# A change to a kernel

A Trainium2 kernel in Tile for eight cores. Each change is traced through the code before it is run; then its result is given, and at the end why.

## The inputs

From the reference program:

~~~python
kernel_name = 'mk_macaron_d1_jaxref_r8_a52be8'
_drawn_inputs = setup_float32
def setup_float32(seed: int=0):
    np.random.seed(seed)
    _w = jnp.asarray
    def _L0_attn_setup():
        import jax, jax.numpy as jnp
        import numpy as np
        E = 256
        H = 3
        key = jax.random.key(0)
        ks = jax.random.split(key, 6)
        B, N = (4, 256)
        x = jax.random.normal(ks[0], (B, N, E), dtype=jnp.float32)
        Wq = jax.random.normal(ks[1], (H, E, E), dtype=jnp.float32) * 0.02
        Wk = jax.random.normal(ks[2], (H, E, E), dtype=jnp.float32) * 0.02
        Wv = jax.random.normal(ks[3], (H, E, E), dtype=jnp.float32) * 0.02
        fc_w = jax.random.normal(ks[4], (E, E), dtype=jnp.float32) * 0.02
        fc_b = jax.random.normal(ks[5], (E,), dtype=jnp.float32) * 0.02
        return {'x': x, 'Wq': Wq, 'Wk': Wk, 'Wv': Wv, 'fc_w': fc_w, 'fc_b': fc_b}
    _L0_attn_in = _L0_attn_setup()
    def _L0_ffn_setup():
        import jax, jax.numpy as jnp
        import numpy as np
        B, S, H = (1, 128, 256)
        F = 128
        E = 16
        K = 2
        NS = 1
        ROUTE_SCALE = 1.0
        key = jax.random.key(0)
        ks = jax.random.split(key, 8)
        def w(k, shape, fan_in):
            return jax.random.normal(k, shape, jnp.float32) * fan_in ** (-0.5)
        return {'hidden_states': jax.random.normal(ks[0], (B, S, H), jnp.float32), 'gate_w': w(ks[1], (H, E), H), 'expert_bias': jnp.zeros((E,), jnp.float32), 'shared_gate_w': w(ks[2], (H, F * NS), H), 'shared_up_w': w(ks[3], (H, F * NS), H), 'shared_down_w': w(ks[4], (F * NS, H), F * NS), 'experts_gate_up': w(ks[5], (E, H, 2 * F), H), 'experts_down': w(ks[6], (E, F, H), F)}
    _L0_ffn_in = _L0_ffn_setup()
    _d = {'L0_attn_x': _L0_attn_in['x'], 'L0_attn_Wq': _L0_attn_in['Wq'], 'L0_attn_Wk': _L0_attn_in['Wk'], 'L0_attn_Wv': _L0_attn_in['Wv'], 'L0_attn_fc_w': _L0_attn_in['fc_w'], 'L0_attn_fc_b': _L0_attn_in['fc_b'], 'L0_ffn_gate_w': _L0_ffn_in['gate_w'], 'L0_ffn_expert_bias': _L0_ffn_in['expert_bias'], 'L0_ffn_shared_gate_w': _L0_ffn_in['shared_gate_w'], 'L0_ffn_shared_up_w': _L0_ffn_in['shared_up_w'], 'L0_ffn_shared_down_w': _L0_ffn_in['shared_down_w'], 'L0_ffn_experts_gate_up': _L0_ffn_in['experts_gate_up'], 'L0_ffn_experts_down': _L0_ffn_in['experts_down']}
    _x0 = _d['L0_attn_x']
    _d['L0_attn_x'] = jax.random.normal(jax.random.fold_in(jax.random.key(0), 1), (4, 512, 256), dtype=_x0.dtype)
    del _x0
    return _d
def setup_float32(seed=0):
    import zlib
    import numpy as np
    out = dict(_drawn_inputs(seed))
    spreads = {'L0_ffn_expert_bias': (0.0, 0.1)}
    factors = {'L0_attn_Wq': 8.0,
     'L0_attn_Wk': 8.0,
     'L0_attn_Wv': 6.719,
     'L0_attn_fc_w': 7.094,
     'L0_attn_fc_b': 4.942}
    for name, (base, spread) in spreads.items():
        noise = np.random.default_rng([zlib.crc32(name.encode()), seed]).standard_normal(out[name].shape)
        drawn = base * np.exp(spread * noise) if base else spread * noise
        out[name] = jnp.asarray(drawn.astype(out[name].dtype))
    for name, factor in factors.items():
        out[name] = (out[name] * factor).astype(out[name].dtype)
    return out
def setup_inputs():
    return {k: jnp.asarray(v).astype(jnp.bfloat16) for k, v in setup_float32(0).items()}
~~~

## The kernel

This version passes the check below.

~~~python
import concourse.bass as bass
import concourse.tile as tile
from concourse import mybir
from concourse.masks import make_identity
from concourse.libnrt import PhysicalAddress, logical_to_physical_core_id, get_dma_mask_from_physical
BF = mybir.dt.bfloat16
F32 = mybir.dt.float32
I32 = mybir.dt.int32
AF = mybir.ActivationFunctionType
ALU = mybir.AluOpType
AX = mybir.AxisListType
POOL = mybir.EngineType.Pool
SP = mybir.EngineType.SP
NE = 16
NH = 3
LN_SET = "natural_log_exp_and_others"
SILU_SET = "silu_and_others"
PR = {
    "cb1": [31.65, 63.48], "B": [-63.93], "u1": [9.75, 57.25], "wg": [-1.9], "dn": [-3.01], "ln2": [12.15, 55.87], "M": [83.68, -151.56],
    "Z": [85.94, 82.37], "Ze": [-164.71, -55.52], "S": [76.16, -3.24], "mx": [81.55, 36.13], "ex": [-64.43, 783.13], "rc": [87.56, 3.33],
    "V": [17.77, 1171.76], "vv": [97.18, 783.63], "AV": [3.16, -73.85], "ev": [-73.88, -59.58], "AVo": [1195.58, 136.22], "x2": [129.21, 101.67],
    "ln3": [21.65, 59.71], "rt2": [22.15, 20.88], "xt": [1157.03, 1196.08], "hw": [0.36], "he": [0.37], "hn": [0.07],
    "cb2": [-20.06, -8.79], "u2": [1197.97, 21.38],
    "ops": [], "fs": [150.0, 150.0], "dr": [0, 0],
}
LANES = (0x001F, 0x03E0, 0xFC00)
def input_shard_spec():
    return {
        "L0_attn_x": ("core_a", ("core_b", "hbm"), None),
        "L0_attn_Wk": (None, None, "core_b"),
        "L0_attn_Wq": (None, None, "hbm"),
        "L0_attn_Wv": (None, None, "core_b"),
        "L0_attn_fc_w": ("hbm", None),
    }
class Ps:
    def __init__(self, n=1):
        self.n, self.users, self.banks = n, [], None
        self.left, self.last = 0, 0.0
class Op:
    pass
class Scheduler:
    LAT = {"pe": 0.2, "act": 0.16, "dve": 0.14, "pool": 0.1}
    def __init__(self, nbanks):
        self.ops, self.nbanks = [], nbanks
    def op(self, eng, fn, deps=(), prio=0, alloc=(), ps=(), at=0.0):
        o = Op()
        o.alts, o.fn, o.prio, o.at = eng, fn, prio, at
        o.deps = [d if isinstance(d, tuple) else (d, 0.0) for d in deps if d is not None]
        o.alloc = list(alloc)
        o.start = None
        o.idx = len(self.ops)
        o.need = sum(p.n for p in o.alloc)
        o.psums = list(alloc) + list(ps)
        for p in o.psums:
            p.users.append(o)
            p.left += 1
        self.ops.append(o)
        return o
    def after(self, o, dep):
        o.deps.append((dep, 0.0))
    def solve(self):
        for o, d in zip(self.ops, PR["ops"]):
            o.prio += d
        for o in self.ops:
            o.wait = len(o.deps)
            o.outs = []
            o.at_eng = {}
        for o in self.ops:
            for d, x in o.deps:
                d.outs.append((o, x))
        live = [o for o in self.ops if o.wait == 0]
        free = {}
        bank = [(0.0, None)] * self.nbanks
        done = 0
        while done < len(self.ops):
            ts = []
            for t, p in bank:
                if p is None:
                    ts.append(t)
                elif p.left == 0:
                    ts.append(p.last + 0.2)
            ts.sort()
            cand, blocked = [], []
            for o in live:
                need = o.need
                best = None
                for eng, cost, *skew in o.alts:
                    s = max(o.at_eng.get(eng, o.at), free.get(eng, 0.0))
                    if need:
                        if len(ts) < need:
                            blocked.append((o.prio, s))
                            continue
                        if ts[need - 1] > s:
                            blocked.append((o.prio, s))
                            s = ts[need - 1]
                    if best is None or s + cost + sum(skew) < best[3] - 1e-9:
                        best = (s, eng, cost, s + cost + sum(skew))
                if best:
                    cand.append((best[0], o.prio, o.idx, o, best[1], best[2]))
            ok = [c for c in cand if not c[3].need or not any(p < c[1] and r <= c[0] for p, r in blocked)] or cand
            assert ok, "no instruction can be placed"
            t0 = min(c[0] for c in ok)
            first = min((c for c in ok if c[0] <= t0 + 1e-9), key=lambda c: (c[1], c[2]))
            s, _, _, o, eng, cost = min((c for c in ok if c[4] == first[4] and c[0] <= t0 + (0.05 if c[1] >= 10 else 0.2 if c[1] >= 0 else 0.5)), key=lambda c: (c[1], c[2]))
            if eng == "pe" and s < 5.0:
                cost *= 1.6
            o.start, o.end, o.eng = s, s + cost, eng
            free[eng] = s + cost
            for p in o.alloc:
                p.banks = []
                for i in sorted(range(self.nbanks), key=lambda i: bank[i][0] if bank[i][1] is None else (bank[i][1].last + 0.2 if bank[i][1].left == 0 else 1e9)):
                    if len(p.banks) < p.n:
                        p.banks.append(i)
                        bank[i] = (s, p)
            for p in o.psums:
                p.left -= 1
                p.last = max(p.last, o.end)
            live.remove(o)
            done += 1
            for u, x in o.outs:
                u.wait -= 1
                for e, *_ in u.alts:
                    u.at_eng[e] = max(u.at_eng.get(e, u.at), o.end + x + (0.0 if eng == e == "pe" else self.LAT[eng]))
                if u.wait == 0:
                    live.append(u)
        self.ops.sort(key=lambda o: (o.start, o.idx))
        return self.ops
    def fill(self, eng, cost, fn, margin):
        held = [[] for _ in range(self.nbanks)]
        for o in self.ops:
            for p in o.alloc:
                for b in p.banks:
                    held[b].append((o.start - 0.3, max(u.end for u in p.users) + 0.3))
        mine = [o for o in self.ops if o.eng == eng]
        for a, b in zip(mine, mine[1:]):
            n = int((b.start - a.end - margin) / cost)
            free = [k for k in range(self.nbanks) if all(e <= a.end or s >= b.start for s, e in held[k])]
            for i in range(n if free else 0):
                o = Op()
                o.alts, o.prio, o.deps, o.alloc, o.idx, o.eng = [], 999, [], [], a.idx, eng
                o.start = a.end + i * cost
                o.end = o.start + cost
                o.fn = lambda g, k=free[-1]: fn(g, k)
                self.ops.append(o)
        self.ops.sort(key=lambda o: (o.start, o.idx))
def kernel(tc, ins, outs):
    nc = tc.nc
    out = outs[0]
    with (
        tc.sbuf_pool(name="sb", bufs=1) as sb,
        tc.psum_pool(name="pp", bufs=1) as pp,
        tc.manual_schedule(),
    ):
        n_tiles = [0]
        def T(shape, dt=BF, name="t"):
            n_tiles[0] += 1
            return sb.tile(shape, dt, name=f"{name}{n_tiles[0]}")
        banks = [pp.tile([128, 512], F32, name=f"b{i}") for i in range(8)]
        S = Scheduler(8)
        EN = {"pe": nc.tensor, "act": nc.scalar, "dve": nc.vector, "pool": nc.gpsimd}
        def view(p, i=0, dt=F32):
            ap = banks[p.banks[i]][:]
            return ap if dt == F32 else ap.bitcast(dt)
        arr = {}
        clock = [0.97, 0.6]
        def load(dst, src, key, kb):
            nc.sync.dma_start(out=dst, in_=src)
            clock[1] += 0.379
            clock[0] = max(clock[0], clock[1]) + kb / 330.0
            arr[key] = clock[0] + 0.95
        xs = T([128, 2, 256])
        gw = T([128, 2, NE])
        wq, wk, wv = (T([128, NH, 2, 128]) for _ in range(3))
        fcw = T([128, 256])
        gu_w = T([128, NE, 2, 256])
        dn_w = T([128, NE, 256])
        sg_w, su_w = T([128, 2, 128]), T([128, 2, 128])
        sd_w = T([128, 256])
        bias_bf = T([128, NE])
        fcb_bf, fcb2 = T([128, 256]), T([128, 256], F32)
        for t in range(2):
            load(xs[:, t], ins["L0_attn_x"][t], ("x", t), 60)
        nc.scalar.preload_act_table_set(LN_SET)
        def load_gu(e, n):
            load(gu_w[:, e : e + n], ins["L0_ffn_experts_gate_up"][e : e + n].rearrange("e (p k) f -> p e k f", p=128), None, 131 * n)
            for q in range(n):
                arr["gu", e + q] = arr[None]
        def load_dn(e, n):
            load(dn_w[:, e : e + n], ins["L0_ffn_experts_down"][e : e + n].rearrange("e p f -> p e f"), None, 65.5 * n)
            for q in range(n):
                arr["dn", e + q] = arr[None]
        load_gu(0, 2)
        load(sg_w[:], ins["L0_ffn_shared_gate_w"][:, :].rearrange("(p k) f -> p k f", k=2), "sg", 65.5)
        load(gw[:], ins["L0_ffn_gate_w"][:, :].rearrange("(p k) e -> p k e", k=2), "gw", 37)
        load(su_w[:], ins["L0_ffn_shared_up_w"][:, :].rearrange("(p k) f -> p k f", k=2), "su", 65.5)
        load_gu(2, 2)
        load(bias_bf[:], ins["L0_ffn_expert_bias"][:].rearrange("(o e) -> o e", o=1).broadcast_to([128, NE]), "bias", 19)
        load_gu(4, 2)
        load(sd_w[:], ins["L0_ffn_shared_down_w"][:, :], "sd", 65.5)
        load_gu(6, 2)
        load_dn(0, 4)
        load_gu(8, 2)
        load_gu(10, 2)
        load_dn(4, 4)
        load_gu(12, 2)
        load_gu(14, 2)
        load_dn(8, 4)
        load_dn(12, 4)
        for name, w in (("wk", wk), ("wq", wq)):
            load(w[:], ins["L0_attn_W" + name[1]][:, :, :].rearrange("h (p k) e -> p h k e", k=2), name, 196)
        load(fcw[:], ins["L0_attn_fc_w"][:, :], "fcw", 65.5)
        load(wv[:], ins["L0_attn_Wv"][:, :, :].rearrange("h (p k) e -> p h k e", k=2), "wv", 196)
        load(fcb_bf[:], ins["L0_attn_fc_b"][:].rearrange("(o e) -> o e", o=1).broadcast_to([128, 256]), "fcb", 64)
        ident = T([128, 128], name="ident")
        eps = T([128, 1], F32)
        ones = T([128, 128])
        warm = T([128, 256])
        nc.vector.memset(warm[:], 0.0)
        make_identity(nc, ident[:])
        nc.gpsimd.memset(eps[:], 1e-5)
        eps4 = T([128, 1], F32)
        nc.gpsimd.memset(eps4[:], 4e-5)
        ident2 = T([128, 128], name="ident2")
        nc.gpsimd.tensor_scalar(ident2[:], ident[:], 2.0, None, op0=ALU.mult)
        nc.gpsimd.memset(ones[:], 1.0)
        gwh = T([128, 2, NE])
        c4 = T([128, 2, 2, 4, 32])
        tie = T([128, NE], F32)
        bias2, bias_half = T([128, 2, NE], F32), T([128, NE], F32)
        nc.gpsimd.memset(c4[:], 0.0)
        for e in range(NE):
            nc.gpsimd.memset(tie[:, e : e + 1], -e * 2.0**-22)
        o_gwh = S.op([("pool", 0.25)], lambda g: g.tensor_scalar(gwh[:], gw[:], 0.5, None, op0=ALU.mult), prio=0, at=arr["gw"] + 0.1)
        o_bias = [S.op([("pool", 0.17)], lambda g, t=t: g.tensor_tensor(bias2[:, t], tie[:], bias_bf[:], op=ALU.add), prio=1, at=arr["bias"] + 0.1) for t in range(2)]
        o_bh = S.op([("pool", 0.17)], lambda g: g.tensor_scalar(bias_half[:], bias2[:, 0], 0.5, None, op0=ALU.add), [o_bias[0]], prio=170)
        xg = [T([128, 4, 2, 128], name="xg") for t in range(2)]
        rcv = [T([128, 4, 256], name="rcv") for t in range(2)]
        mT = T([128, 2, 2, NH * 128], name="mT")
        bT = T([128, 2, 2, NH * 128], name="bT")
        gath = [T([128, 8, 256], name="gath") for t in range(2)]
        def dve(cost, fn, deps, prio, ps=(), at=0.0):
            return S.op([("dve", cost)], fn, deps, prio, ps=ps, at=at)
        def pol(fn, deps, prio, cost=0.12):
            return S.op([("pool", cost)], fn, deps, prio)
        def act(cost, fn, deps, prio, ps=(), at=0.0):
            return S.op([("act", cost)], fn, deps, prio, ps=ps, at=at)
        def pe(cols, fn, deps, prio, alloc=(), ps=(), at=0.0):
            return S.op([("pe", cols / 1950.0)], fn, deps, prio, alloc=alloc, ps=ps, at=at)
        def evac(dst, src, n, deps, prio, p, mul=None, engs="ad", bf=False):
            extra = 0.09 if mul is not None and not isinstance(mul, float) else 0.0
            alts = []
            if "a" in engs:
                alts.append(("act", 0.055 + n * 0.00083 + extra))
            if "d" in engs:
                alts.append(("dve", (0.065 + n * 0.00052) if bf and mul is None else 0.065 + n * 0.00104 + extra * 0.7, PR["he"][0]))
            def fn(g):
                if g is nc.scalar:
                    g.copy(dst, src()) if mul is None else g.mul(dst, src(), mul)
                else:
                    g.tensor_copy(dst, src()) if mul is None else g.tensor_scalar(dst, src(), mul, None, op0=ALU.mult)
            return S.op(alts, fn, deps, prio, ps=[p])
        def tpose(srcs, dst, deps, prio, engs="ad", at=0.0):
            p = Ps()
            n = len(srcs)
            def fn(g):
                for i, s in enumerate(srcs):
                    g.transpose(view(p, 0, BF)[:, 128 * i : 128 * i + 128], s, ident[:])
            o = pe(128 * n, fn, deps, prio, alloc=[p], at=at)
            return evac(dst, lambda: view(p, 0, BF)[:, 0 : 128 * n].rearrange("p (k n) -> p k n", n=128), 128 * n, [o], prio, p, engs=engs, bf=True)
        def halves(ap):
            return [ap[:, 0:128], ap[:, 128:256]]
        def evenodd(ap):
            v = ap.rearrange("p (n k) -> p k n", k=2)
            return [v[:, 0], v[:, 1]]
        def newton(mv, y, deps, prio):
            ve, nv, tt = T([128, 1], F32), T([128, 1], F32), T([128, 1], F32)
            a = S.op([("dve", 0.07), ("pool", 0.18)], lambda g: g.tensor_scalar(ve[:], mv[:, 1:2], 4e-5, None, op0=ALU.add), deps, prio)
            b = S.op([("dve", 0.07), ("pool", 0.15)], lambda g: g.tensor_scalar(y[:].bitcast(I32), ve[:].bitcast(I32), -0.5, 1597463007.0, op0=ALU.mult, op1=ALU.add), [a], prio)
            c = S.op([("dve", 0.07), ("pool", 0.18)], lambda g: g.tensor_scalar(nv[:], ve[:], -0.5, None, op0=ALU.mult), [a], prio)
            def cube(g):
                if g is nc.vector:
                    g.scalar_tensor_tensor(tt[:], y[:], nv[:], y[:], op0=ALU.mult, op1=ALU.mult)
                else:
                    g.tensor_scalar(tt[:], y[:], y[:], nv[:], op0=ALU.mult, op1=ALU.mult)
            def step(g):
                if g is nc.vector:
                    g.scalar_tensor_tensor(y[:], tt[:], 1.5, y[:], op0=ALU.add, op1=ALU.mult)
                else:
                    g.tensor_scalar(y[:], tt[:], 1.5, y[:], op0=ALU.add, op1=ALU.mult)
            for _ in range(2):
                t = S.op([("dve", 0.13, PR["hn"][0]), ("pool", 0.315)], cube, [b, c], prio)
                b = S.op([("dve", 0.07, PR["hn"][0]), ("pool", 0.235)], step, [t], prio)
            return b
        def layernorm(p, dst, deps, prio, split, table=None):
            st, mv, y, xn = T([128, 6], F32), T([128, 2], F32), T([128, 1], F32), T([128, 256])
            src = lambda: view(p)[:, 0:256]
            a = dve(0.335, lambda g: g.bn_stats(st[:], src()), deps, prio, ps=[p])
            b = dve(0.075, lambda g: g.bn_aggr(mv[:], st[:]), [a], prio)
            if table:
                lv = T([128, 1], F32)
                r = act(0.19, lambda g: g.activation(lv[:], mv[:, 1:2], AF.Ln, bias=eps4[:]), [b, table], prio)
                r = act(0.1, lambda g: g.activation(y[:], lv[:], AF.Exp, scale=-0.5), [r], prio)
            else:
                r = newton(mv, y, [b], prio)
            x = dve(0.452, lambda g: g.tensor_scalar(xn[:], src(), mv[:, 0:1], y[:], op0=ALU.subtract, op1=ALU.mult), [r], prio, ps=[p])
            return tpose(split(xn[:]), dst, [x], prio), x, r
        def select(th, sgn, f, ts, deps, prio):
            sc, sel, w = (T([128, 2, NE], F32) for _ in range(3))
            m8, den, rec = T([128, 2, 8], F32), T([128, 2], F32), T([128, 2], F32)
            sl = slice(ts[0], ts[-1] + 1)
            a = dve(0.08, lambda g: g.tensor_scalar(sc[:, sl], th[:, sl], 0.5 * sgn, 0.5, op0=ALU.mult, op1=ALU.add), deps, prio)
            b = dve(0.1, lambda g: g.tensor_tensor(sel[:, sl], sc[:, sl], bias2[:, sl], op=ALU.add), [a] + o_bias, prio)
            m = [dve(0.085, lambda g, t=t: g.max(m8[:, t], sel[:, t]), [b], prio) for t in ts]
            ws = [
                dve(
                    0.15,
                    lambda g, t=t: g.scalar_tensor_tensor(w[:, t], sel[:, t], m8[:, t, 1:2], sc[:, t], op0=ALU.is_ge, op1=ALU.mult, accum_out=den[:, t : t + 1]),
                    [m[i]],
                    prio,
                )
                for i, t in enumerate(ts)
            ]
            d = dve(0.07, lambda g: g.tensor_scalar(den[:, sl], den[:, sl], 1e-20, None, op0=ALU.add), ws, prio)
            r = dve(0.075, lambda g: g.reciprocal(rec[:, sl], den[:, sl]), [d], prio)
            return [
                dve(
                    0.163,
                    lambda g, t=t: g.tensor_scalar(c4[:, f, t, :, 0:NE], w[:, t].unsqueeze(1).to_broadcast([128, 4, NE]), rec[:, t : t + 1], None, op0=ALU.mult),
                    [r],
                    prio,
                )
                for t in ts
            ]
        def select_raw(th, t, deps, prio):
            sc, sel = T([128, NE], F32), T([128, NE], F32)
            m8, den, rec = T([128, 8], F32), T([128, 1], F32), T([128, 1], F32)
            four = lambda ap: ap.unsqueeze(1).to_broadcast([128, 4, NE])
            a = dve(0.1, lambda g: g.scalar_tensor_tensor(sel[:], th[:], 0.5, bias_half[:], op0=ALU.mult, op1=ALU.add), deps, prio)
            b = dve(0.08, lambda g: g.tensor_scalar(sc[:], th[:], 0.5, 0.5, op0=ALU.mult, op1=ALU.add), deps, prio + 0.01)
            m = dve(0.085, lambda g: g.max(m8[:], sel[:]), [a], prio)
            c = dve(
                0.21,
                lambda g: g.scalar_tensor_tensor(c4[:, 1, t, :, 0:NE], four(sel[:]), m8[:, 1:2], four(sc[:]), op0=ALU.is_ge, op1=ALU.mult, accum_out=den[:]),
                [m, b],
                prio,
            )
            d = dve(0.07, lambda g: g.tensor_scalar(den[:], den[:], 0.5, 2e-20, op0=ALU.mult, op1=ALU.add), [c], 170)
            return c, rec, dve(0.075, lambda g: g.reciprocal(rec[:], den[:]), [d], 170)
        def broadcast_comb(f, t, cB, deps, prio, direct=0, width=4):
            cT = T([128, 1, 128])
            o = tpose([c4[:, f, t].rearrange("p a b -> p (a b)")], cT[:], deps, prio)
            res = []
            for half in range(4 // width):
                p = Ps(width)
                def fn(g, p=p, half=half):
                    for r in range(4):
                        for q in range(width):
                            i = width * half + q
                            g.matmul(
                                view(p, q)[:, 128 * r : 128 * r + 128],
                                ident[32 * i : 32 * i + 16, 36 * i + r : 36 * i + r + 1].to_broadcast([16, 128]),
                                cT[32 * i : 32 * i + 16, 0],
                                start=True,
                                stop=True,
                            )
                m = pe(730, fn, [o], prio + 0.01 * half, alloc=[p])
                for q in range(width):
                    i = width * half + q
                    if width * half + q < direct:
                        res.append((m, p, q))
                    else:
                        res.append(evac(cB[:, 4 * i : 4 * i + 4, t], lambda q=q, p=p: view(p, q).rearrange("p (r n) -> p r n", r=4), 512, [m], prio + 0.002 * i, p))
            return res
        class Unit:
            pass
        def gate_up(kind, e, t, xT_, deps, prio, table):
            u = Unit()
            u.kind, u.e, u.t = kind, e, t
            p = Ps()
            n = u.n = 128 if kind == "s" else 256
            def fn(g):
                ps = view(p).rearrange("p (a n) -> p a n", a=2)
                for half in range(2):
                    if kind == "p":
                        for q in range(2):
                            for k in range(2):
                                g.matmul(ps[:, half, 128 * q : 128 * q + 128], gu_w[:, e + q, k, 128 * half : 128 * half + 128], xT_[:, k], start=k == 0, stop=k == 1)
                    else:
                        for k in range(2):
                            lhs = (su_w if half else sg_w)[:, k] if e < 0 else gu_w[:, e, k, 128 * half : 128 * half + 128]
                            g.matmul(ps[:, half, 0:n], lhs, xT_[:, k], start=k == 0, stop=k == 1)
            at = arr["su"] if e < 0 else arr["gu", e + 1 if kind == "p" else e]
            o = pe(4 * n, fn, deps, prio, alloc=[p], at=at)
            s, u.g = T([128, n]), T([128, n])
            c = 0.065 + n * 0.00106
            o = act(0.055 + n * 0.00083, lambda g: g.activation(s[:], view(p)[:, 0:n], AF.Silu), [o, table], prio, ps=[p])
            u.og = dve(c, lambda g: g.tensor_tensor(u.g[:], s[:], view(p)[:, 256 : 256 + n], op=ALU.mult), [o], prio, ps=[p])
            u.oa = o
            u.h, u.oh, u.prio = u.g, u.og, prio
            return u
        def weigh(u, cB, src):
            u.h = T([128, 256])
            b = src[u.e // 4]
            if isinstance(b, tuple):
                m, p, i = b
                c = 128 * (u.e % 4)
                u.oh = dve(0.336, lambda g: g.tensor_tensor(u.h[:], u.g[:], view(p, i)[:, c : c + 256], op=ALU.mult), [u.og, m], u.prio + PR["wg"][0], ps=[p])
            else:
                u.oh = S.op(
                    [("dve", 0.205, PR["hw"][0]), ("pool", 0.63)],
                    lambda g: g.tensor_tensor(u.h[:].rearrange("p (a b) -> p a b", a=2), u.g[:].rearrange("p (a b) -> p a b", a=2), cB[:, u.e : u.e + 2, u.t], op=ALU.mult),
                    [u.og, b],
                    u.prio + PR["wg"][0],
                )
        def down(u, acc, deps, first, last, alloc=False, base=None):
            def fn(g):
                a = view(acc)[:, 0:256]
                if base is not None:
                    g.matmul(a, ident2[:], base, start=True, stop=False)
                if u.kind == "p":
                    for q in range(2):
                        g.matmul(a, u.h[:, 128 * q : 128 * q + 128], dn_w[:, u.e + q], start=first and base is None and q == 0, stop=last and q == 1)
                else:
                    g.matmul(a, u.h[:], sd_w[:], start=first and base is None, stop=last, skip_group_check=last)
            at = arr["sd"] if u.e < 0 else arr["dn", u.e + 1]
            n = (512 if u.kind == "p" else 256) + (256 if base is not None else 0)
            return pe(n, fn, [u.oh, *deps], u.prio + PR["dn"][0], alloc=[acc] if alloc else [], ps=[] if alloc else [acc], at=at)
        def chain_down(units, acc, base=None):
            prev = None
            for i, u in enumerate(units):
                prev = down(u, acc, [prev], i == 0, i == len(units) - 1, i == 0, base if i == 0 else None)
            return prev
        with tc.collective(
            replica_groups=[list(range(8))],
            shared_outs=[xg[0][:], xg[1][:], rcv[0][:], rcv[1][:], gath[0][:], gath[1][:], mT[:], bT[:]],
            sems=9,
        ) as cc:
            def send_group(dst, srcs, s):
                for arm in tc.SwitchCoreId([POOL], n=256):
                    par = arm.node_id_4 & 1
                    lg = arm.logical % 128
                    ts = []
                    for j in range(1, 4):
                        ph = PhysicalAddress.from_phys(logical_to_physical_core_id(lg ^ j, par, trn_type="TRN2"))
                        ts.append(bass.RemoteDMATransfer(dma_engine_mask=LANES[j - 1], src=srcs[j - 1], dst=bass.Dst(dst[:, j], rid=ph.rid, pnc=ph.pnc, write_sem=cc.sems[s].sem)))
                    cc.remote_dma_fused(ts, local_sem=cc.sems[8])
                cc.wait_inc(cc.sems[s], 16, acquire=[dst[:, 1:4]])
            def send_block(dst, src, s):
                for arm in tc.SwitchCoreId([POOL], n=256):
                    par = arm.node_id_4 & 1
                    lg = arm.logical % 128
                    q = lg % 4
                    to = [PhysicalAddress.from_phys(logical_to_physical_core_id(lg ^ j, par, trn_type="TRN2")) for j in range(4)]
                    d = dst[:, q // 2, q % 2]
                    cc.remote_dma_fused(
                        [bass.RemoteDMATransfer(dma_engine_mask=0xFFFF, src=src, dsts=[bass.Dst(d, rid=ph.rid, pnc=ph.pnc, write_sem=cc.sems[s].sem) for ph in to])],
                        local_sem=cc.sems[8],
                    )
                cc.wait_inc(cc.sems[s], 64, acquire=[dst[:]])
            sent = []
            def send_root(g, src, s, last):
                for arm in tc.SwitchCoreId([POOL], n=256):
                    par = arm.node_id_4 & 1
                    lg = arm.logical % 128
                    r = lg % 8
                    root = PhysicalAddress.from_phys(logical_to_physical_core_id(lg - r, par, trn_type="TRN2"))
                    mask = lambda ph: get_dma_mask_from_physical(ph % 128, root.phys % 128)
                    if r:
                        cc.remote_dma(g[:, r], src, remote_sem=cc.sems[s], pid=root.pnc, routing_id=root.rid, dma_engine_mask=mask(arm.pa.phys), local_sem=cc.sems[8])
                    else:
                        tot = sum(bin(mask(logical_to_physical_core_id(lg + j, par, trn_type="TRN2"))).count("1") for j in range(1, 8))
                        cc.wait_inc(cc.sems[s], tot, acquire=[g[:, 1:8]])
                    if last:
                        own = bin(mask(arm.pa.phys)).count("1") if r else 0
                        cc.wait_inc(cc.sems[8], 6 * 16 + 2 * own, block_collective=True)
            pw = Ps()
            for i in range(8):
                pe(262, lambda g: g.matmul(view(pw)[:, 0:256], warm[:, 0:128], warm[:], start=True, stop=True), [], -10, alloc=[] if i else [pw], ps=[pw] if i else [], at=0.2)
            for i in range(5):
                pe(256, lambda g: g.matmul(view(pw)[:, 0:256], warm[:, 0:128], warm[:], start=True, stop=True), [], 60, ps=[pw], at=2.7)
            xT = T([128, 2, 256])
            o_xT = []
            for t in range(2):
                p = Ps()
                o_xT.append(None)
                def fn(g, t=t, p=p):
                    for k in range(2):
                        g.transpose(view(p, 0, BF)[:, 128 * k : 128 * k + 128], evenodd(xs[:, t])[k], ident[:])
                o = pe(256, fn, [], 0, alloc=[p], at=arr["x", t])
                o_xT[t] = evac(xT[:, :, 128 * t : 128 * t + 128], lambda p=p: view(p, 0, BF)[:, 0:256].rearrange("p (k n) -> p k n", n=128), 256, [o], 0, p, engs="d" if t else "a", bf=True)
            st1, mv1, lv1, rs1 = T([128, 2, 6], F32), T([128, 2, 2], F32), T([128, 2], F32), T([128, 2], F32)
            ag = []
            for t in range(2):
                a = dve(0.335, lambda g, t=t: g.bn_stats(st1[:, t], xs[:, t]), [], -1, at=arr["x", t])
                ag.append(dve(0.075, lambda g, t=t: g.bn_aggr(mv1[:, t], st1[:, t]), [a], -1))
            o_rs = []
            for t in range(2):
                a = act(0.19, lambda g, t=t: g.activation(lv1[:, t : t + 1], mv1[:, t, 1:2], AF.Ln, bias=eps[:]), [ag[t]], -1)
                o_rs.append(act(0.1, lambda g, t=t: g.activation(rs1[:, t : t + 1], lv1[:, t : t + 1], AF.Exp, scale=-0.5), [a], -1))
            o_silu1 = act(1.283, lambda g: g.preload_act_table_set(SILU_SET), o_rs, -1)
            xnT1 = T([128, 2, 256])
            o_xn = []
            for t in range(2):
                xn = T([128, 256])
                a = dve(0.256, lambda g, t=t, xn=xn: g.tensor_scalar(xn[:], xs[:, t], mv1[:, t, 0:1], rs1[:, t : t + 1], op0=ALU.subtract, op1=ALU.mult), [o_rs[t]], -1)
                o_xn.append(tpose(evenodd(xn[:]), xnT1[:, :, 128 * t : 128 * t + 128], [a], -1, engs="d"))
            pl = Ps()
            def fn(g):
                lg = view(pl)[:, 0:48].rearrange("p (a e) -> p a e", a=3)
                for k in range(2):
                    g.matmul(lg[:, 2], ones[:], gwh[:, k], start=k == 0, stop=k == 1)
                for t in range(2):
                    for k in range(2):
                        g.matmul(lg[:, t], xT[:, k, 128 * t : 128 * t + 128], gwh[:, k], start=k == 0, stop=k == 1)
            o = pe(150, fn, o_xT + [o_gwh], 0, alloc=[pl])
            cs, nl, th1 = T([128, NE], F32), T([128, 2, NE], F32), T([128, 2, NE], F32)
            a = dve(0.08, lambda g: g.tensor_copy(cs[:], view(pl)[:, 32:48]), [o], 0, ps=[pl])
            o_th = []
            for t in range(2):
                b = dve(0.146, lambda g, t=t: g.scalar_tensor_tensor(nl[:, t], cs[:], mv1[:, t, 0:1], view(pl)[:, 16 * t : 16 * t + 16], op0=ALU.mult, op1=ALU.subtract), [a, ag[t]], 0, ps=[pl])
                o_th.append(act(0.2, lambda g, t=t: g.activation(th1[:, t], nl[:, t], AF.Tanh, scale=rs1[:, t : t + 1]), [b, o_silu1], 0))
            cB1 = T([128, NE, 2, 128], name="cB")
            o_c4 = select(th1, -1.0, 0, [0, 1], o_th, 0)
            o_cB1 = [broadcast_comb(0, t, cB1, [o_c4[t]], PR["cb1"][t], width=4) for t in range(2)]
            def weight_product(dst, wa, rhs, scale, deps, prio, at, sem):
                part = T([128, NH * 128])
                p = Ps()
                def fn(g):
                    for h in range(NH):
                        for k in range(2):
                            g.matmul(view(p)[:, 128 * h : 128 * h + 128], wa[:, h, k], rhs(k, h), start=k == 0, stop=k == 1)
                o = pe(768, fn, deps, prio, alloc=[p], at=at)
                o = evac(part[:], lambda: view(p)[:, 0:384], 384, [o], prio, p, mul=scale)
                return (S.op([("pool", 0.5)], lambda g: send_block(dst, part[:], sem), [o], prio), 2.3)
            o_bT = weight_product(bT, wk, lambda k, h: wq[:, h, k], 1.0 / 16, [], PR["B"][0], arr["wq"], 7)
            us = [[], []]
            KINDS = [("s", -1)] + [("p", e) for e in range(0, NE, 2)]
            o_exp = act(1.283, lambda g: g.preload_act_table_set(LN_SET), [], PR["xt"][0])
            for t in range(2):
                for i, (kind, e) in enumerate(KINDS):
                    u = gate_up(kind, e, t, xnT1[:, :, 128 * t : 128 * t + 128], [o_xn[t]], PR["u1"][t] + 2 * i, o_silu1)
                    if e >= 0:
                        weigh(u, cB1, o_cB1[t])
                    S.after(o_exp, u.oa)
                    us[t].append(u)
            for o in o_th:
                S.after(o_exp, o)
            res = [Ps(), Ps()]
            o_own, o_xg, o_ln2 = [], [], []
            for t in range(2):
                o = chain_down(us[t][1:3] + us[t][:1] + us[t][3:], res[t], xs[:, t])
                o, x, _ = layernorm(res[t], xg[t][:, 0], [o], PR["ln2"][t], halves, o_exp if t else None)
                o_ln2.append(x)
                o_own.append(o)
                s = S.op([("pool", 0.5)], lambda g, t=t: send_group(xg[t], [xg[t][:, 0]] * 3, t), [o], 5 + t)
                o_xg.append((s, 2.1))
            fcT = T([128, 2, 128])
            o = tpose(evenodd(fcw[:]), fcT[:], [], PR["M"][0], at=arr["fcw"])
            o_mT = weight_product(mT, wv, lambda k, h: fcT[:, k], 2.0 / 3, [o], PR["M"][1], arr["wv"], 6)
            o_fcb2 = S.op([("pool", 0.4)], lambda g: g.tensor_scalar(fcb2[:], fcb_bf[:], 2.0, None, op0=ALU.mult), [], 190, at=arr["fcb"])
            zT = T([128, 2, NH, 2, 128], name="zT")
            eT = T([128, 2, NH, 4, 128], name="eT")
            vv = T([128, 2, NH, 256], name="vv")
            pe_sb = T([128, 2, 3, 256], name="pe")
            o_e = []
            o_rcv = []
            O = []
            o_x2 = []
            for t in range(2):
                o_z = []
                for h in range(NH):
                    p = Ps()
                    def fn(g, h=h, t=t, p=p):
                        for et in range(2):
                            for k in range(2):
                                g.matmul(view(p)[:, 128 * et : 128 * et + 128], bT[:, k, et, 128 * h : 128 * h + 128], xg[t][:, 0, k], start=k == 0, stop=k == 1)
                    o = pe(512, fn, [o_own[t], o_bT], PR["Z"][t], alloc=[p])
                    o_z.append(evac(zT[:, t, h].rearrange("p a b -> p (a b)"), lambda p=p: view(p)[:, 0:256], 256, [o], PR["Ze"][t], p))
                o_rc = []
                o_et = []
                for h in range(NH):
                    p = Ps()
                    nm, sm, rc = T([128, 1], F32), T([128, 1], F32), T([128, 1], F32)
                    def fn(g, h=h, t=t, p=p):
                        for k in range(2):
                            g.matmul(view(p).rearrange("p (a b) -> p a b", a=4), zT[:, t, h, k], xg[t][:, :, k, :], start=k == 0, stop=k == 1)
                    o = pe(1024, fn, [o_z[h], o_xg[t]], PR["S"][t], alloc=[p])
                    o = dve(0.6, lambda g, p=p, nm=nm: g.tensor_reduce(nm[:], view(p), axis=AX.X, op=ALU.max, negate=True), [o], PR["mx"][t], ps=[p])
                    o = act(0.67, lambda g, p=p, nm=nm, sm=sm, h=h, t=t: g.activation(eT[:, t, h].rearrange("p a b -> p (a b)"), view(p), AF.Exp, bias=nm[:], accum_out=sm[:]), [o, o_exp], PR["ex"][t], ps=[p])
                    o_et.append(o)
                    o_e.append(o)
                    rcp = dve(0.075, lambda g, rc=rc, sm=sm: g.reciprocal(rc[:], sm[:]), [o], PR["rc"][t])
                    o_rc.append((rcp, rc))
                o_v = []
                pv = [Ps(), Ps()]
                for h in range(NH):
                    p, c = (pv[0], 256 * h) if h < 2 else (pv[1], 0)
                    def fn(g, h=h, t=t, p=p, c=c):
                        for k in range(2):
                            g.matmul(view(p)[:, c : c + 256].rearrange("p (a b) -> p a b", a=2), xg[t][:, 0, k], mT[:, k, :, 128 * h : 128 * h + 128], start=k == 0, stop=k == 1)
                    o = pe(512, fn, [o_own[t], o_mT, o if h == 1 else None], PR["V"][t], alloc=[] if h == 1 else [p], ps=[p] if h == 1 else [])
                    o_v.append(evac(vv[:, t, h], lambda p=p, c=c: view(p)[:, c : c + 256], 256, [o, o_rc[h][0]], PR["vv"][t], p, mul=o_rc[h][1][:]))
                pP = [Ps(), Ps(), Ps()]
                for h in range(NH):
                    def fn(g, h=h, t=t, pP=pP):
                        for j in range(1, 4):
                            g.matmul(view(pP[j - 1])[:, 0:256], eT[:, t, h, j], vv[:, t, h], start=h == 0, stop=h == NH - 1)
                    o = pe(768, fn, [o_v[h], o_et[h], o if h else None], PR["AV"][t], alloc=[] if h else pP, ps=pP if h else [])
                    def fn(g, h=h, t=t):
                        g.matmul(view(res[t])[:, 0:256], eT[:, t, h, 0], vv[:, t, h], start=False, stop=True, skip_group_check=True)
                    o_own_av = pe(256, fn, [o_v[h], o_et[h], o_own_av if h else o_ln2[t]], PR["AVo"][t], ps=[res[t]])
                ev = [evac(pe_sb[:, t, j], lambda p=pP[j]: view(p)[:, 0:256], 256, [o], PR["ev"][t], pP[j]) for j in range(2)]
                ev.append(dve(0.335, lambda g, t=t, p=pP[2]: g.tensor_tensor(pe_sb[:, t, 2], view(p)[:, 0:256], fcb2[:], op=ALU.add), [o, o_fcb2], PR["ev"][t], ps=[pP[2]]))
                s = S.op([("pool", 0.5)], lambda g, t=t: send_group(rcv[t], [pe_sb[:, t, j] for j in range(3)], 2 + t), ev, 5 + t)
                def fn(g, t=t):
                    for j in range(1, 4):
                        g.matmul(view(res[t])[:, 0:256], ident[:], rcv[t][:, j], start=False, stop=True, skip_group_check=True)
                o_x2.append(pe(768, fn, [o_own_av, (s, 2.1)], PR["x2"][t], ps=[res[t]]))
            cB2 = T([128, NE, 2, 128], name="cB")
            fin, fin_s = T([128, 2, 256]), T([128, 2, 256], F32)
            ov = out[:, :, :].rearrange("(a t) (q p) d -> p a q t d", p=128, t=2)
            def store(t):
                g = gath[t][:].rearrange("p (a q) d -> p a q d", a=2)
                for arm in tc.SwitchCoreId([SP], n=256):
                    if arm.logical % 8 == 0:
                        nc.sync.dma_start(out=ov[:, 0, 0, t], in_=fin[:, t])
                        nc.sync.dma_start(out=ov[:, 0, 1:4, t], in_=g[:, 0, 1:4])
                        nc.sync.dma_start(out=ov[:, 1, :, t], in_=g[:, 1])
            for t in range(2):
                xnT3 = T([128, 2, 128])
                o_xn3, o_ln3, o_r = layernorm(res[t], xnT3[:], [o_x2[t]], PR["ln3"][t], evenodd, None if t else o_exp)
                if t == 0:
                    o_silu2 = act(1.283, lambda g: g.preload_act_table_set(SILU_SET), o_e + [o_r], PR["xt"][1])
                p = Ps()
                def fn(g, xnT3=xnT3, p=p):
                    for k in range(2):
                        g.matmul(view(p)[:, 0:16], xnT3[:, k], gw[:, k], start=k == 0, stop=k == 1)
                o = pe(60, fn, [o_xn3], PR["rt2"][t], alloc=[p])
                th = T([128, NE], F32)
                o = act(0.08, lambda g, th=th, p=p: g.activation(th[:], view(p)[:, 0:16], AF.Tanh, scale=0.5), [o, o_silu2], PR["rt2"][t], ps=[p])
                o_c, rec, o_rec = select_raw(th, t, [o, o_bh], PR["rt2"][t])
                o_cB = broadcast_comb(1, t, cB2, [o_c], PR["cb2"][t], direct=PR["dr"][t])
                us = []
                for i, (kind, e) in enumerate(KINDS):
                    u = gate_up(kind, e, t, xnT3, [o_xn3], PR["u2"][t] + 2 * i, o_silu2)
                    if e >= 0:
                        weigh(u, cB2, o_cB)
                    us.append(u)
                acc = Ps()
                o = down(us[0], res[t], [o_ln3], False, True)
                o_s = evac(fin_s[:, t], lambda t=t: view(res[t])[:, 0:256], 256, [o], PR["fs"][t], res[t], mul=0.5)
                o = chain_down(us[1:], acc)
                o = dve(0.396, lambda g, t=t, acc=acc, rec=rec: g.scalar_tensor_tensor(fin[:, t], view(acc)[:, 0:256], rec[:], fin_s[:, t], op0=ALU.mult, op1=ALU.add), [o, o_s, o_rec], 9, ps=[acc])
                def fn(g, t=t):
                    sent.append(t)
                    send_root(gath[t], fin[:, t], 4 + t, len(sent) == 2)
                    store(t)
                S.op([("pool", 0.5)], fn, [o], 9)
            S.solve()
            S.fill("pe", 0.135, lambda g, k: g.matmul(banks[k][:, 0:256], warm[:, 0:128], warm[:], start=True, stop=True), 0.2)
            for o in S.ops:
                o.fn(EN[o.eng])
~~~

## The check

Each version is built for the chip and then run in the instruction-level simulator with its race detector on. The run must end, and the outputs must be finite and agree with the reference within bounds. A version can fail by a data race, a semaphore race, a deadlock, NaN or inf, wrong values, a read of memory that it has not written, or a refusal by the build. The simulator fills memory that was never written with NaN and refuses most reads of bytes that still belong to an earlier tile. Tile gives a tile its slot at its first write; tiles of one tag take their slots in the order in which the code first writes them, while other ready work may be reordered; a deadlock over slots is found when the kernel is built.

## Change 1, to the kernel above

~~~diff
--- before.py
+++ after.py
@@ -21,7 +21,7 @@
     "V": [17.77, 1171.76], "vv": [97.18, 783.63], "AV": [3.16, -73.85], "ev": [-73.88, -59.58], "AVo": [1195.58, 136.22], "x2": [129.21, 101.67],
     "ln3": [21.65, 59.71], "rt2": [22.15, 20.88], "xt": [1157.03, 1196.08], "hw": [0.36], "he": [0.37], "hn": [0.07],
     "cb2": [-20.06, -8.79], "u2": [1197.97, 21.38],
-    "ops": [], "fs": [150.0, 150.0], "dr": [0, 0],
+    "ops": [], "in": [500.0, 500.0], "fs": [150.0, 150.0], "dr": [0, 0],
 }
 LANES = (0x001F, 0x03E0, 0xFC00)
 def input_shard_spec():
@@ -214,14 +214,14 @@
         ident = T([128, 128], name="ident")
         eps = T([128, 1], F32)
         ones = T([128, 128])
+        ident2 = T([128, 128], name="ident2")
+        nc.gpsimd.tensor_scalar(ident2[:], ident[:], 2.0, None, op0=ALU.mult)
         warm = T([128, 256])
         nc.vector.memset(warm[:], 0.0)
         make_identity(nc, ident[:])
         nc.gpsimd.memset(eps[:], 1e-5)
         eps4 = T([128, 1], F32)
         nc.gpsimd.memset(eps4[:], 4e-5)
-        ident2 = T([128, 128], name="ident2")
-        nc.gpsimd.tensor_scalar(ident2[:], ident[:], 2.0, None, op0=ALU.mult)
         nc.gpsimd.memset(ones[:], 1.0)
         gwh = T([128, 2, NE])
         c4 = T([128, 2, 2, 4, 32])
@@ -412,23 +412,22 @@
                     [u.og, b],
                     u.prio + PR["wg"][0],
                 )
-        def down(u, acc, deps, first, last, alloc=False, base=None):
+        def down(u, acc, deps, first, last, alloc=False):
             def fn(g):
                 a = view(acc)[:, 0:256]
-                if base is not None:
-                    g.matmul(a, ident2[:], base, start=True, stop=False)
                 if u.kind == "p":
                     for q in range(2):
-                        g.matmul(a, u.h[:, 128 * q : 128 * q + 128], dn_w[:, u.e + q], start=first and base is None and q == 0, stop=last and q == 1)
+                        g.matmul(a, u.h[:, 128 * q : 128 * q + 128], dn_w[:, u.e + q], start=first and q == 0, stop=last and q == 1, skip_group_check=not alloc)
                 else:
-                    g.matmul(a, u.h[:], sd_w[:], start=first and base is None, stop=last, skip_group_check=last)
+                    g.matmul(a, u.h[:], sd_w[:], start=first, stop=last, skip_group_check=not alloc)
             at = arr["sd"] if u.e < 0 else arr["dn", u.e + 1]
-            n = (512 if u.kind == "p" else 256) + (256 if base is not None else 0)
+            n = 512 if u.kind == "p" else 256
             return pe(n, fn, [u.oh, *deps], u.prio + PR["dn"][0], alloc=[acc] if alloc else [], ps=[] if alloc else [acc], at=at)
-        def chain_down(units, acc, base=None):
-            prev = None
+        def chain_down(units, acc, prev=None):
+            fresh = prev is None
             for i, u in enumerate(units):
-                prev = down(u, acc, [prev], i == 0, i == len(units) - 1, i == 0, base if i == 0 else None)
+                first = fresh and i == 0
+                prev = down(u, acc, [] if first else [prev], first, i == len(units) - 1, first)
             return prev
         with tc.collective(
             replica_groups=[list(range(8))],
@@ -473,11 +472,12 @@
                     if last:
                         own = bin(mask(arm.pa.phys)).count("1") if r else 0
                         cc.wait_inc(cc.sems[8], 6 * 16 + 2 * own, block_collective=True)
-            pw = Ps()
+            res = [Ps(), Ps()]
+            pw = res[0]
             for i in range(8):
                 pe(262, lambda g: g.matmul(view(pw)[:, 0:256], warm[:, 0:128], warm[:], start=True, stop=True), [], -10, alloc=[] if i else [pw], ps=[pw] if i else [], at=0.2)
             for i in range(5):
-                pe(256, lambda g: g.matmul(view(pw)[:, 0:256], warm[:, 0:128], warm[:], start=True, stop=True), [], 60, ps=[pw], at=2.7)
+                o_w = pe(256, lambda g: g.matmul(view(pw)[:, 0:256], warm[:, 0:128], warm[:], start=True, stop=True), [], 60, ps=[pw], at=2.7)
             xT = T([128, 2, 256])
             o_xT = []
             for t in range(2):
@@ -545,10 +545,20 @@
                     us[t].append(u)
             for o in o_th:
                 S.after(o_exp, o)
-            res = [Ps(), Ps()]
             o_own, o_xg, o_ln2 = [], [], []
             for t in range(2):
-                o = chain_down(us[t][1:3] + us[t][:1] + us[t][3:], res[t], xs[:, t])
+                if t:
+                    o = pe(256, lambda g: g.matmul(view(res[1])[:, 0:256], ident2[:], xs[:, 1], start=True, stop=False), [], PR["in"][1], alloc=[res[1]], at=arr["x", 1])
+                else:
+                    o = S.op(
+                        [("act", 0.264), ("dve", 0.205)],
+                        lambda g: g.mul(view(res[0])[:, 0:256], xs[:, 0], 2.0) if g is nc.scalar else g.tensor_scalar(view(res[0])[:, 0:256], xs[:, 0], 2.0, None, op0=ALU.mult),
+                        [o_w],
+                        PR["in"][0],
+                        ps=[res[0]],
+                        at=arr["x", 0],
+                    )
+                o = chain_down(us[t][1:3] + us[t][:1] + us[t][3:], res[t], o)
                 o, x, _ = layernorm(res[t], xg[t][:, 0], [o], PR["ln2"][t], halves, o_exp if t else None)
                 o_ln2.append(x)
                 o_own.append(o)
@@ -612,10 +622,16 @@
                 ev = [evac(pe_sb[:, t, j], lambda p=pP[j]: view(p)[:, 0:256], 256, [o], PR["ev"][t], pP[j]) for j in range(2)]
                 ev.append(dve(0.335, lambda g, t=t, p=pP[2]: g.tensor_tensor(pe_sb[:, t, 2], view(p)[:, 0:256], fcb2[:], op=ALU.add), [o, o_fcb2], PR["ev"][t], ps=[pP[2]]))
                 s = S.op([("pool", 0.5)], lambda g, t=t: send_group(rcv[t], [pe_sb[:, t, j] for j in range(3)], 2 + t), ev, 5 + t)
-                def fn(g, t=t):
-                    for j in range(1, 4):
-                        g.matmul(view(res[t])[:, 0:256], ident[:], rcv[t][:, j], start=False, stop=True, skip_group_check=True)
-                o_x2.append(pe(768, fn, [o_own_av, (s, 2.1)], PR["x2"][t], ps=[res[t]]))
+                rs = [T([128, 256]), T([128, 256])]
+                o = (s, 2.1)
+                for j in range(2):
+                    o = S.op(
+                        [("dve", 0.205), ("pool", 0.63)],
+                        lambda g, t=t, j=j, rs=rs: g.tensor_tensor(rs[j][:], rs[0][:] if j else rcv[t][:, 1], rcv[t][:, 2 + j], op=ALU.add),
+                        [o],
+                        PR["x2"][t],
+                    )
+                o_x2.append(pe(256, lambda g, t=t, rs=rs: g.matmul(view(res[t])[:, 0:256], ident[:], rs[1][:], start=False, stop=True, skip_group_check=True), [o_own_av, o], PR["x2"][t], ps=[res[t]]))
             cB2 = T([128, NE, 2, 128], name="cB")
             fin, fin_s = T([128, 2, 256]), T([128, 2, 256], F32)
             ov = out[:, :, :].rearrange("(a t) (q p) d -> p a q t d", p=128, t=2)
~~~

### Trace

1. The diff in order.
 - `PR` gains `"in": [500.0, 500.0]`, two scheduling priorities.
 - The allocation of `ident2` and its `nc.gpsimd.tensor_scalar(ident2[:], ident[:], 2.0, ...)` move above `make_identity(nc, ident[:])`. Buffers: `ident`, `ident2`.
 - `down` and `chain_down` lose `base`; `chain_down` takes `prev`; `skip_group_check=not alloc`.
 - `res` is created early, and `pw = res[0]`, so the warm-up matmuls use the bank of the first residual; `o_w` names the last of them.
 - Residual seed: t=1 by a TensorE matmul with `ident2`; t=0 by an act or dve write of `2 * xs[:, 0]` into PSUM.
 - Three identity matmuls over `rcv` become two adds into `rs` and one matmul.

2. `PR["in"]` is read as `PR["in"][1]` and `PR["in"][0]`, so both indices exist. `PR["ops"]` is still an empty list, so no priority offsets fall out of step with the op numbering. Closed.

3. Who writes `ident` before `ident2` reads it? The lines now run: `ident = T(...)`, `eps = T(...)`, `ones = T(...)`, `ident2 = T(...)`, `nc.gpsimd.tensor_scalar(ident2[:], ident[:], 2.0, None, op0=ALU.mult)`, then the memset of `warm`, then `make_identity(nc, ident[:])`. These are direct calls, not `S.op` entries, so they are emitted when Python reaches them, and the pool runs under `tc.manual_schedule()`. Before the moved line, `ident` is named only at its allocation. The loads above fill `xs`, `gu_w`, `sg_w`, `gw` and other weights; none of them fills `ident`.

4. Could dependency tracking put the read after `make_identity`? Dependencies follow the order in which the code makes accesses. The read comes first, so the only edge it can form with `make_identity` is write-after-read, which keeps `make_identity` behind the read. No write exists that the read could wait on. At this read `ident` has had no first write at all, which is also the event that gives a tile its slot. The read of 128 x 128 bf16 elements, 256 bytes a partition, is therefore of memory never written, on every core and every schedule.

5. Where would those values go if the read were let through? The simulator's fill is NaN, and `ident2 = 2 * NaN` is NaN. `ident2` is written nowhere else. For t=1, `g.matmul(view(res[1])[:, 0:256], ident2[:], xs[:, 1], start=True, stop=False)` would fill `res[1]` with NaN, which goes on through layernorm to `xg[1]` and the output. So the read is not dead: it has a consumer, though only for t=1 now.

6. The PSUM seed for t=0: does a matmul with `start=False` add onto an act or dve write? The Trainium skill's page on PSUM states that ScalarE and VectorE writes neither set nor clear the written-bits, and a matmul without the first flag accumulates where the bit is set. The warm-up matmuls write `view(pw)[:, 0:256]` with 128 stationary columns and `start=True`, so columns 0 to 255 have their bit set on all four quadrants. The first chain call has `prev` set, so `fresh` is False and `first` is False for every unit; all downs use `start=False`. They add onto `2 * xs[:, 0]`.

7. Can anything clear those bits or take the bank between? A later start in the same bank would clear them. `res[0]` counts every user in `p.left`, and `solve` releases a bank only at `p.left == 0`, after the last residual read for t=0. `fill` takes a bank only if it lies outside the `held` interval, which runs to the end of the last user. Eight warm-ups at priority -10 precede five at priority 60. All five share `at=2.7`, equal priority and ascending `idx`, so `o_w` is the last placed on pe. The seed depends on `o_w`. Closed: no start follows the seed in that bank.

8. Is the seed legal and is its source loaded? The output is F32, which meets the 4-byte rule for PSUM writes; its input `xs[:, 0]` is bf16 in SBUF, loaded by the first sync DMA. Pool is not among its alternatives, `[("act", 0.264), ("dve", 0.205)]`, so no GpSimd PSUM access arises.

9. `chain_down(us[1:], acc)` in the last part: `prev` is None, `fresh` is True, the first unit gets `first=True` and allocates, with `start=True` only for q=0. Units 1 to 7 get `start=False`. In `down(us[0], res[t], [o_ln3], False, True)` `alloc` is False, so the group check is skipped as before. For `res[1]` the seeding matmul allocates the bank and the chain lists it as a user. Counts agree.

10. The `rs` adds: j=0 writes `rs[0]` from `rcv[t][:, 1]` and `rcv[t][:, 2]`; j=1 writes `rs[1]` from `rs[0]` and `rcv[t][:, 3]`. All three receive slots are covered by `acquire=[dst[:, 1:4]]` in `send_group`, and the first add depends on `s`. The tiles are fresh per t and in SBUF, so dve or pool may do the add. The matmul depends on the second add and on `o_own_av`. The sum over j = 1, 2, 3 is the same apart from bf16 rounding of two adds. Growth is 4 x 512 = 2048 bytes a partition.

11. Weighing: the PSUM reuse and the receive sums close. The fault found is the moved scaling of `ident`, met at one of the first GpSimd instructions, before any matmul or remote DMA, and certain on every schedule. The NaN in `res[1]` would be its later consequence, so the read itself ranks first. The forecast is a failure by a read of `ident` before anything has written it.

Verdict before the run: it reads memory that it has not written, or goes out of bounds (chance of passing: 3 in 100).

### Result

The version read memory that it had not written, or went out of bounds.

~~~text
concourse.bass_interp.WorkerFailure: Worker process crashed during simulation: 1 (exit code 1), 2 (exit code 1), 3 (exit code 1), 4 (exit code 1), 5 (exit code 1), 6 (exit code 1), 7 (exit code 1), 8 (exit code 1)
Worker 1 raised RuntimeError: Attempt to read data for sbuf tensor ident15_149 (id: 20) accessed memory that's uninitialized
(The other workers' errors are in this exception's `raised`, and on stderr.)
~~~

## Why change 1 failed

Another version passed the same check. Against the failing version (the hunks that bear on the fault; 4 others are left out):

~~~diff
--- before.py
+++ after.py
@@ -214,14 +214,14 @@
         ident = T([128, 128], name="ident")
         eps = T([128, 1], F32)
         ones = T([128, 128])
-        ident2 = T([128, 128], name="ident2")
-        nc.gpsimd.tensor_scalar(ident2[:], ident[:], 2.0, None, op0=ALU.mult)
         warm = T([128, 256])
         nc.vector.memset(warm[:], 0.0)
         make_identity(nc, ident[:])
         nc.gpsimd.memset(eps[:], 1e-5)
         eps4 = T([128, 1], F32)
         nc.gpsimd.memset(eps4[:], 4e-5)
+        ident2 = T([128, 128], name="ident2")
+        nc.gpsimd.tensor_scalar(ident2[:], ident[:], 2.0, None, op0=ALU.mult)
         nc.gpsimd.memset(ones[:], 1.0)
         gwh = T([128, 2, NE])
         c4 = T([128, 2, 2, 4, 32])
~~~

The message names `ident15_149`, read while uninitialized. `ident` is the 15th tile that `T` makes, and the changed code calls `nc.gpsimd.tensor_scalar(ident2[:], ident[:], 2.0, None, op0=ALU.mult)` directly, not through `S.op`, before `make_identity(nc, ident[:])`. No line before it writes `ident`: the loads fill weights, biases and `xs` only. Dependencies follow the order in which the code makes accesses, so the only edge between the two keeps `make_identity` behind the read. The read therefore meets bytes nobody wrote, on all eight workers.

The rule, that a read of unwritten memory is refused, comes from the check and the message; the order comes from the code.

The repair's printed hunk deletes the two early lines and puts them back after `make_identity`. That cures the fault: the read now has a producer to wait for. The other hunks do not bear on this message.

A chip would be harmed too (not run). SBUF there would hold whatever was left, `ident2` would be twice that, and it is written nowhere else. In the failing version `ident2[:]` is the stationary operand of the matmul that seeds `res[1]`, so the t=1 residual and everything after it would be wrong unless the bytes left there happened to be an identity already.

The trace in hindsight. The forecast was right, and by the real cause. Steps 3 and 4 decided it: no write of `ident` precedes the moved line, and program order gives the read no producer. Step 5's reach is right: only t=1 uses `ident2` in the failing version. Recounted: eight plus five warm-up matmuls, columns 0 to 255, `rs` at 4 x 512 = 2048 bytes. The result confirms the read; the run ended there, so the PSUM seed over the warm-up bits in steps 6 and 7 stays untested by it. No second fault was named.

To carry over. When a setup instruction that is issued directly, outside the scheduler's ops, is moved up, check that each tile it reads is already written by an earlier line, since tracked dependencies cannot reach a later writer.
